# A change to a kernel

A Trainium2 kernel in raw Bass. Each change is traced through the code before it is run; then its result is given, and at the end why.

## The inputs

From the reference program:

~~~python
kernel_name = 'mk_flamingo_gated_d2_seqx_r8_3686c6'
~~~

The reference program's inputs, by name, type and shape:

~~~text
x: float32 [8, 56, 128]
ctx_1024: float32 [8, 1500, 128]
g_xattn: float32 [2]
g_ffn: float32 [2]
L0_ffn_gamma_x: float32 [128]
L0_ffn_gamma_slot: float32 [128]
L0_ffn_slot_embeds: float32 [8, 64, 128]
L0_ffn_w1: float32 [128, 512]
L0_ffn_w2: float32 [512, 128]
L1_xattn_W: float32 [128, 256]
L1_xattn_b: float32 [128]
L1_ffn_W1: float32 [8, 128, 512]
L1_ffn_b1: float32 [8, 512]
L1_ffn_W2: float32 [8, 512, 128]
L1_ffn_b2: float32 [8, 128]
L1_ffn_gate_w: float32 [128, 8]
L1_ffn_gate_b: float32 [8]
L1_ffn_temperature: float32 []
~~~

## The kernel

This version passes the check below. Parts that the changes do not touch are left out, as marked.

~~~python
from contextlib import ExitStack
import concourse.bass as bass
from concourse import mybir
F32 = mybir.dt.float32
BF16 = mybir.dt.bfloat16
I32 = mybir.dt.int32
ALU = mybir.AluOpType
ACT = mybir.ActivationFunctionType
AX = mybir.AxisListType
P = 128
LN_EPS = 1e-5
RMS_EPS = 1e-12
TINY = 1e-37
INF = 1e30
PAD_D2 = 1e35
def gated_stack(nc, x, ctx_in, g_xattn, g_ffn, gamma_x, gamma_slot, slot_embeds, w1, w2, Wc, bc,
                eW1, eb1, eW2, eb2, gate_w, gate_b, temperature, out):
    B, S, D = x.shape
    L = ctx_in.shape[1]
    LPB = P // B
    C = LPB - 1
    N = L // C
    R = N + 1
    STEPS = S + C - 1
    TT = B // 2
    SP = P // 2
    NS, NT, _ = slot_embeds.shape
    SLOTS = NS * NT
    KS = SLOTS // P
    HID = w1.shape[1]
    Q = HID // P
    E = eW1.shape[0]
    assert D == P and C * N == L and B * LPB == P and S <= SP
    LAST_KEY = 4 * L + 8
    assert LAST_KEY < 2 * 8192
    TG = 5
    GPB = C // TG
    NG = B * GPB
    HALVES = ((0, 8), (8, C))
    DG = 5
    DSPANS = [(0, 1), (1, DG)] + [(n, n + DG) for n in range(DG, STEPS, DG)]
    ND = len(DSPANS)
    SPANS = [(DG * n, DG * n + DG) for n in range(STEPS // DG - 1)] + [(STEPS - DG, STEPS - 2), (STEPS - 2, STEPS)]
    NSP = len(SPANS)
    SMALL_AT = 2
    EXIT = 8192.0
    TIE = 2.0 ** -60
    RING = 6
    KEYS_A = 14
    WARM_AT = 8
    KEYS_WARM, MASK_WARM, NORM_WARM = 20, 7, (1, 1, 6)
    TAIL_C = 4
    XT_BANKS = {2: (5, 6, 7, 0), 3: (0, 1, 2, 3), 4: (0, 1, 2, 3)}
    H_BANKS = (5, 6, 7, 4)
    LAST_BANKS = (3, 6, 7, 2)
    START_WARM = 10
    ACT_SQ = 5
    POOL_SQ = 8
    with ExitStack() as stack:
        def sb(name, shape, dt=F32):
            return stack.enter_context(nc.sbuf_tensor(name, shape, dt))
        def sem(name):
            return stack.enter_context(nc.semaphore(name))
        ctx_n = sb("ctx_n", [P, B * C, D])
        region_x = sb("region_x", [P, B * L])
        ctx_t = region_x[:, :].rearrange("p (g n) -> p g n", n=N)
        move_w = region_x[:, 0:STEPS * R // 2].bitcast(BF16).rearrange("p (s n) -> p s n", n=R)
        moves = region_x[:, STEPS * R // 2:STEPS * R // 2 + RING * DG * N].bitcast(BF16)\
            .rearrange("p (h r n) -> p h r n", h=2, r=RING * DG)
        up_r, side_r = moves[:, 0, :, :], moves[:, 1, :, :]
        ew1_s = region_x[:, 7072:7072 + E * HID].rearrange("p (e f) -> p e f", e=E)
        disp_e = region_x[:, 0:KS * B * SP].rearrange("p (k b s) -> p k b s", k=KS, b=B)
        comb_e = region_x[:, 2048:2048 + TT * SLOTS].rearrange("p (t n) -> p t n", t=TT)
        xw_s = region_x[:, 4096:4096 + TT * HID].rearrange("p (t f) -> p t f", t=TT)
        ht_s = region_x[:, 0:2 * Q * B * SP].rearrange("p (r q n) -> p r q n", r=2, q=Q)
        region_d = sb("region_d", [P, STEPS * P])
# ... lines 77 to 79 left out
        acc_t = region_d[:, 0:B * SP]
        part_t = region_d[:, 1024:1024 + 2 * B * SP].rearrange("p (r n) -> p r n", r=2)
        wt_b = region_d[:, 4096:4096 + E * B * S].rearrange("p (e n) -> p e n", e=E)
        wt_t = region_d[0:E, 512:512 + TT * P]
        disp_t = region_d[:, 0:TT * SLOTS].rearrange("p (t n) -> p t n", t=TT)
        comb_t = region_d[:, 2048:2048 + KS * B * SP].rearrange("p (k n) -> p k n", k=KS)
        NHR = 4
# ... lines 87 to 93 left out
        wt_rows = nc.dram_tensor("wt_rows", (E, B * S), F32).ap()
        x_s = sb("x_s", [P, TT, D])
# ... lines 96 to 107 left out
        ident = sb("ident", [P, P])
# ... lines 109 to 127 left out
        row4b = sb("row4b", [P, C])
        csum_g = sb("csum_g", [P, B, GPB])
        csum = sb("csum", [P, B])
        csum_b = sb("csum_b", [P, B, SP])
        gx_b = sb("gx_b", [P, 2])
        gf_b = sb("gf_b", [P, 2])
        tgx = sb("tgx", [P, 2])
        tgf = sb("tgf", [P, 2])
        tgr = sb("tgr", [P, TT])
        gam_x = sb("gam_x", [P, 1])
        gam_s = sb("gam_s", [P, 1])
        se_n = sb("se_n", [P, KS, D])
        se_sq = sb("se_sq", [P, KS])
        se_r = sb("se_r", [P, KS])
        se_t = sb("se_t", [P, SLOTS])
        w1_s = sb("w1_s", [P, HID])
        w2_s = sb("w2_s", [P, Q, D])
        wc_n = sb("wc_n", [P, 2, D])
        wc_t = sb("wc_t", [P, 2, D])
        bc_s = sb("bc_s", [1, D])
        b1_n = sb("b1_n", [E * Q, P])
        b1_t = sb("b1_t", [P, E * Q])
        b2_s = sb("b2_s", [E, D])
        gw_s = sb("gw_s", [P, E])
        gb_b = sb("gb_b", [P, E])
        temp_s = sb("temp_s", [P, 1])
        rtemp = sb("rtemp", [P, 1])
        d_max = sb("d_max", [P, KS, B])
        d_sum = sb("d_sum", [P, KS, B])
        d_inv = sb("d_inv", [P, KS, B])
        c_nmax = sb("c_nmax", [P, TT])
        c_sum = sb("c_sum", [P, TT])
        c_inv = sb("c_inv", [P, TT])
        gates = sb("gates", [P, TT, E])
        top = sb("top", [P, TT, 8])
        top_i = sb("top_i", [P, TT, 8], mybir.dt.uint32)
        top_f = sb("top_f", [P, TT, 2])
        e_iota = sb("e_iota", [P, E])
        gdiff = sb("gdiff", [P, TT])
        gexp = sb("gexp", [P, TT])
        gden = sb("gden", [P, TT])
        wgt = sb("wgt", [P, 2, TT])
        wt1 = sb("wt1", [P, TT, E])
        wt2 = sb("wt2", [P, TT, E])
        wt = sb("wt", [P, TT, E])
        ps = stack.enter_context(nc.psum_tensor("ps", [P, 8, 512], F32))
# ... lines 174 to 184 left out
        dve_c = sem("dve_c")
# ... lines 186 to 190 left out
        small_ps = sem("small_ps")
        small_up = sem("small_up")
# ... lines 193 to 228 left out
        lc_exp = sem("lc_exp")
        d_inv_up = sem("d_inv_up")
        disp_ps = sem("disp_ps")
        disp_up = sem("disp_up")
        comb_ps = sem("comb_ps")
        comb_up = sem("comb_up")
        h_ps = sem("h_ps")
        h_up = sem("h_up")
        z_up = sem("z_up")
        y_ps = sem("y_ps")
        y_up = sem("y_up")
        hy_used = sem("hy_used")
        f0_ps = sem("f0_ps")
        f0_used = sem("f0_used")
        xa_ps = sem("xa_ps")
        g_ps = sem("g_ps")
        gd_up = sem("gd_up")
        ge_up = sem("ge_up")
        wt_up = sem("wt_up")
        wtt_ps = sem("wtt_ps")
        wtt_up = sem("wtt_up")
        b2_ps = sem("b2_ps")
        eh_ps = sem("eh_ps")
        eh_up = sem("eh_up")
        eo_ps = sem("eo_ps")
        eo_up = sem("eo_up")
        fin_up = sem("fin_up")
        wt_in = [sem(f"wt_in{e}") for e in range(E)]
        wt_out = sem("wt_out")
        fin_ps = sem("fin_ps")
        pads2 = sem("pads2")
        aa_pool = sem("aa_pool")
        sq_up = sem("sq_up")
        aa_act = sem("aa_act")
        under_up = sem("under_up")
        acc_up = sem("acc_up")
        se_sum = sem("se_sum")
        se_root = sem("se_root")
        g_in = sem("g_in")
        se_in = sem("se_in")
        w12_in = sem("w12_in")
        relu_up = sem("relu_up")
        def bank(i):
            return ps[:, i, :]
        keys_b = bank(0)[:, 0:B * (S + 1)].rearrange("p (b s) -> p b s", b=B)
        keys_u = bank(6)[:, 0:B * (S + 1)].rearrange("p (b s) -> p b s", b=B)
        def tokens(ap):
            return ap.rearrange("p (b s) -> p b s", b=B)[:, :, 0:S]
        def lane(b, c):
            return LPB * b + 1 + c
        QUARTER = N // 32 * 32
        def ring(s):
            return s % (RING * DG)
        def spread(at, steps):
            return bank(at)[:, 0:steps * N].rearrange("p (s n) -> p s n", n=N)
        def diagonal(b, c0, c1, row0, row1):
            base = prod[row0:row1, c0, lane(b, c0):lane(b, c0) + 1]
            return bass.AP(tensor=base.tensor, offset=base.offset,
                           ap=[list(base.ap[0]), [P + 1, c1 - c0], [P, S]])
        SMALL_ALL = 16 * 9
        CONSTS = 6
        SIGN_LAG, EXIT_LAG, WEIGH_LAG = 4, 5, 6
        Z_BANKS, W_BANKS = (3, 4), (6, 7)
        def slot_tile(n):
            return n // (2 * KS), n % 2, n // 2 % KS
        block = stack.enter_context(nc.Block())
        @block.sync
        def _(sp):
            sp.wait_ge(zeroed, 1)
            for h in range(2):
                sp.dma_start(x_s[SP * h:SP * h + S, :, :],
                             x[h::2, :, :].rearrange("t s d -> s t d")).then_inc(x_in, 16)
            for b in range(B):
                src = ctx_in[b, :, :].rearrange("(c p) d -> p c d", p=N)
                size = C // len(ctx_part[b])
                for j, part in enumerate(ctx_part[b]):
                    for p0, p1 in ((0, 96), (96, N)):
                        sp.dma_start(ctx_n[p0:p1, C * b + size * j:C * b + size * (j + 1), :],
                                     src[p0:p1, size * j:size * (j + 1), :]).then_inc(part, 16)
                if b == 1:
                    sp.dma_start(se_n[:, :, :], slot_embeds.rearrange("e t d -> (e t) d").rearrange("(k p) d -> p k d", p=P))\
                       .then_inc(se_in, 16)
            sp.dma_start(w1_s[:, :], w1).then_inc(w12_in, 16)
            sp.dma_start(w2_s[:, :, :], w2.rearrange("(q p) d -> p q d", p=P)).then_inc(w12_in, 16)
            sp.dma_start(gx_b[:, :], g_xattn.unsqueeze(0).to_broadcast([P, 2])).then_inc(g_in, 16)
            sp.dma_start(gf_b[:, :], g_ffn.unsqueeze(0).to_broadcast([P, 2])).then_inc(g_in, 16)
            for dst, src in (
                (wc_n[:, :, :], Wc.rearrange("e (h d) -> e h d", h=2)),
                (b1_n[:, :], eb1.rearrange("e (q p) -> (e q) p", p=P)),
                (gam_x[:, :], gamma_x.unsqueeze(1)),
                (gam_s[:, :], gamma_slot.unsqueeze(1)),
                (bc_s[:, :], bc.unsqueeze(0)),
                (b2_s[:, :], eb2),
                (gw_s[:, :], gate_w),
                (gb_b[:, :], gate_b.unsqueeze(0).to_broadcast([P, E])),
                (temp_s[:, :], temperature.unsqueeze(0).to_broadcast([P, 1])),
            ):
                sp.dma_start(dst, src).then_inc(small_in, 16)
            sp.wait_ge(prod_ps, 2 * B)
            sp.dma_start(ew1_s, eW1.rearrange("e d f -> d e f")).then_inc(ew1_in, 16)
            sp.wait_ge(gap_up, STEPS)
            sp.wait_ge(u_up, STEPS)
            sp.dma_start(ew2_s, eW2.rearrange("e (q p) d -> p e q d", p=P)).then_inc(ew2_in, 16)
            sp.wait_ge(wtt_up, 1)
            sp.dma_start(wt_rows.rearrange("e (b s) -> e b s", b=B), tokens(wt_t[:, :])).then_inc(wt_out, 16)
            sp.wait_ge(wt_out, 16)
            for e in range(E):
                sp.dma_start(wt_b[:, e, :], wt_rows[e:e + 1, :].to_broadcast([P, B * S])).then_inc(wt_in[e], 16)
            for t in range(0, TT, 2):
                sp.wait_ge(fin_up, t + 2)
                for h in range(2):
                    sp.dma_start(out[2 * t + h:2 * t + 4:2, :, :].rearrange("t s d -> s t d"),
                                 x_s[SP * h:SP * h + S, t:t + 2, :]).then_inc(out_done, 16)
            sp.wait_ge(out_done, 16 * TT)
        @block.gpsimd
        def _(pool):
            g = nc.gpsimd
            g.memset(eps[:, :], LN_EPS).then_inc(consts, 1)
            g.memset(ident[:, :], 0.0).then_inc(consts, 1)
            g.memset(ones[:, :], 1.0).then_inc(consts, 1)
            pool.wait_ge(consts, 3)
            g.affine_select(out=ident[:, :], in_=ident[:, :], compare_op=ALU.not_equal, fill=1.0, base=0,
                            pattern=[[-1, P]], channel_multiplier=1).then_inc(consts, 1)
            g.iota(lane_i[:, :], pattern=[[0, 1]], base=0, channel_multiplier=1).then_inc(consts, 1)
            g.iota(key_row[:, :], pattern=[[4, N]], base=4 - 4 * N, channel_multiplier=0,
                   allow_small_or_imprecise_dtypes=True).then_inc(consts, 1)
            g.memset(prod[:, 0:C - 1, :], PAD_D2).then_inc(pads, 1)
            g.memset(prod[:, S:STEPS, :], PAD_D2).then_inc(pads, 1)
            g.memset(prod[:, C - 1:S, 0:P:LPB], PAD_D2).then_inc(pads, 1)
            g.memset(turn[:, :], 0.0).then_inc(pads, 1)
            g.memset(tiny[:, :], TINY).then_inc(pads2, 1)
            g.memset(lane_sel[:, :], 0.0).then_inc(pads, 1)
            pool.wait_ge(pads, 5)
            g.affine_select(out=turn[:, :], in_=turn[:, :], compare_op=ALU.not_equal, fill=1.0, base=0,
                            pattern=[[-1, N]], channel_multiplier=1).then_inc(pads, 1)
            pool.wait_ge(pads, 6)
            g.affine_select(out=turn[:, :], in_=turn[:, :], compare_op=ALU.not_equal, fill=1.0, base=-N,
                            pattern=[[0, N]], channel_multiplier=1).then_inc(pads, 1)
            g.affine_select(out=lane_sel[:, :], in_=lane_sel[:, :], compare_op=ALU.not_equal, fill=1.0,
                            base=-1, pattern=[[-LPB, B]], channel_multiplier=1).then_inc(pads2, 1)
            g.iota(nrow4[:, :], pattern=[[-4 * N, C]], base=-4, channel_multiplier=-4,
                   allow_small_or_imprecise_dtypes=True).then_inc(pads2, 1)
            g.iota(row4b[:, :], pattern=[[4 * N, C]], base=6, channel_multiplier=4,
                   allow_small_or_imprecise_dtypes=True).then_inc(pads2, 1)
            g.iota(e_iota[:, :], pattern=[[1, E]], base=0, channel_multiplier=0,
                   allow_small_or_imprecise_dtypes=True).then_inc(pads2, 1)
            for b in range(B):
                for part in ctx_part[b]:
                    pool.wait_ge(part, 32)
                if b >= 2:
                    pool.wait_ge(aa_pool, b - 1)
                if b >= 1:
                    pool.wait_ge(sq_up, b)
                rows = ctx_n[0:N, C * b + ACT_SQ:C * b + ACT_SQ + POOL_SQ, :]
                g.tensor_tensor(squares[0:N, b % 2, :, :], rows, rows, ALU.mult).then_inc(sq_up, 1)
            pool.wait_ge(prod_ps, 2 * B)
            g.memset(move_w[:, :, 0:1], 0.0).then_inc(own_side, 1)
            pool.wait_ge(dist_ps, ND)
            g.memset(mask[0:N, :, :, S:SP], 0.0).then_inc(pads2, 1)
            pool.wait_ge(exp_ps, 2 * TT)
            g.memset(disp_e[:, :, :, S:SP], 0.0).then_inc(pads2, 1)
            pool.wait_ge(hy_used, B * KS)
            pool.wait_ge(f0_used, TT)
            for dst in (acc_t, part_t[:, (E - 1) % 2, :]):
                g.memset(dst.rearrange("p (b s) -> p b s", b=B)[:, :, S:SP], 0.0).then_inc(pads2, 1)
        @block.scalar
        def _(act):
            a = nc.scalar
            def roots(n, h):
                pair = slice(2 * h, 2 * h + 2)
                act.wait_ge(var_up, 4 * (n - 1) + 2 * h + 2)
                if n == 2:
                    a.activation(vr[:, 0, pair], mv[:, pair, 1], ACT.Sqrt)
                a.activation(vr[:, 1, pair], mv[:, pair, 1], ACT.Sqrt, bias=eps[:, 0:1]).then_inc(root_up, 1)
            def tokens_out(n, t, scale=1.0):
                act.wait_ge(xt_ps, TT * (n - 1) + t + 1)
                a.activation(xt_s[:, t * P:(t + 1) * P], bank(XT_BANKS[n][t])[:, 0:P], ACT.Copy,
                             scale=scale).then_inc(xt_up, 1)
            act.wait_ge(consts, 4)
            for i, scale in enumerate((1.0, TIE, EXIT, -1.0)):
                a.activation(scaled_i[:, i, :], ident[:, :], ACT.Copy, scale=scale).then_inc(scaled_i_up, 1)
            roots(1, 0)
            roots(1, 1)
            nsq = [0]
            def context_out(k):
                act.wait_ge(ctx_ps, k + 1)
                a.activation(region_x[:, k * TG * N:(k + 1) * TG * N], bank(k % 3)[:, 0:TG * N], ACT.Copy,
                             accum_out=csum_g[:, k // GPB, k % GPB:k % GPB + 1]).then_inc(ctx_up, 1)
            def norms(b, chunks):
                for c in chunks:
                    if nsq[0] >= 2:
                        act.wait_ge(aa_act, nsq[0] - 1)
                    a.activation(junk_a[0:N, nsq[0] % 2, :], ctx_n[0:N, C * b + c, :], ACT.Square,
                                 accum_out=aa_n[0:N, lane(b, c):lane(b, c) + 1]).then_inc(aa_act, 1)
                    nsq[0] += 1
            for k in range(GPB):
                context_out(k)
            act.wait_ge(xt_ps, TT)
            a.activation(xt_s[:, :], bank(6), ACT.Copy, scale=-2.0).then_inc(xt_up, 1)
            a.activation(xsq_s[:, :], bank(6), ACT.Square).then_inc(xt_up, 1)
            norms(0, range(2))
            context_out(GPB)
            act.wait_ge(bb_ps, 1)
            a.activation(bb_s[:, :, :].rearrange("p b s -> p (b s)"), bank(6), ACT.Copy).then_inc(bb_up, 1)
            norms(0, range(2, ACT_SQ))
            norms(1, range(0, ACT_SQ, GPB))
# ... lines 435 to 440 left out
            for n in range(WEIGH_LAG + NSP):
# ... lines 442 to 451 left out
                if 0 <= n - SIGN_LAG < NSP:
                    m = n - SIGN_LAG
                    s0, s1 = SPANS[m]
                    act.wait_ge(gap_up, s1)
                    rows = side_r[:, ring(s0):ring(s0) + s1 - s0, :]
                    a.activation(rows, rows, ACT.Sign, bias=tiny[:, 0:1]).then_inc(sign_up, 1)
                if 0 <= n - EXIT_LAG < NSP:
                    m = n - EXIT_LAG
                    s0, s1 = SPANS[m]
                    act.wait_ge(exit_ps, m + 1)
                    a.activation(up_r[:, ring(s0):ring(s0) + s1 - s0, :], spread(Z_BANKS[m % 2], s1 - s0),
                                 ACT.Sign).then_inc(exit_up, 1)
                if 0 <= n - WEIGH_LAG < NSP:
                    m = n - WEIGH_LAG
                    s0, s1 = SPANS[m]
                    act.wait_ge(weigh_ps, m + 1)
                    a.activation(move_w[:, s0:s1, 1:R], spread(W_BANKS[m % 2], s1 - s0),
                                 ACT.Copy, bias=-EXIT).then_inc(weigh_up, 1)
                if n == SMALL_AT:
                    act.wait_ge(small_ps, 1)
                    a.activation(wc_t[:, :, :].rearrange("p h d -> p (h d)"), bank(7)[:, 0:2 * D], ACT.Copy).then_inc(small_up, 1)
                    a.activation(b1_t[:, :], bank(7)[:, 2 * D:2 * D + E * Q], ACT.Copy).then_inc(small_up, 1)
                    act.wait_ge(small_ps, 2)
                    a.activation(se_t[:, :], bank(5), ACT.Copy, scale=gam_s[:, 0:1]).then_inc(small_up, 1)
            act.wait_ge(keys_up, STEPS - KEYS_A + 1)
            for b in range(B):
                last = a.activation(keys_x[:, b, KEYS_A:S + 1], keys[:, KEYS_A:S + 1], ACT.Copy,
                                    scale=lane_sel[:, b:b + 1])
            last.then_inc(keys_a, 1)
            act.wait_ge(g_in, 32)
            a.activation(tgx[:, :], gx_b[:, :], ACT.Tanh).then_inc(tg_up, 1)
            a.activation(tgf[:, :], gf_b[:, :], ACT.Tanh).then_inc(tg_up, 1)
            act.wait_ge(pads2, 6)
            act.wait_ge(kb_ps, 1)
            for c in range(C):
                if c >= 2:
                    act.wait_ge(mask_up, c - 1)
                a.activation(under[0:N, c % 2, :, :], keys_u[0:N, :, 1:S + 1], ACT.Relu,
                             bias=nrow4[0:N, c:c + 1]).then_inc(under_up, 1)
            roots(2, 0)
            tokens_out(2, 0, gam_x[:, 0:1])
            tokens_out(2, 1, gam_x[:, 0:1])
            roots(2, 1)
            def xw_out(t):
                act.wait_ge(xw_ps, t + 1)
                a.activation(xw_s[:, t, :], bank(1 + t), ACT.Copy).then_inc(xw_up, 1)
            xw_out(0)
            xw_out(1)
# ... lines 500 to 510 left out
            for t in range(TT):
                act.wait_ge(disp_ps, t + 1)
                a.activation(disp_t[:, t, :], bank(XT_BANKS[2][t]), ACT.Copy).then_inc(disp_up, 1)
            act.wait_ge(d_inv_up, 1)
            for n in range(B * KS):
# ... lines 516 to 529 left out
            for n in range(E * Q):
# ... lines 531 to 537 left out
                a.activation(tokens(ht_s[:, e % 2, q, :]), bank(n % 3)[:, 0:B * S].rearrange("p (b s) -> p b s", b=B),
                             ACT.Gelu, bias=b1_t[:, n:n + 1]).then_inc(eh_up, 1)
        @block.tensor
        def _(pe):
            T = nc.tensor
            pe.wait_ge(consts, 4)
            def keep_warm(times, free_bank=7):
                for _ in range(times):
                    T.matmul(bank(free_bank)[:, 0:P], ones[:, :], ident[:, :], start=True, stop=True)
            def transpose_tokens(n, t):
                pe.wait_ge(xn_up, TT * (n - 1) + t + 1)
                to, at = (6, t * P) if n == 1 else (XT_BANKS[n][t], 0)
                T.transpose(bank(to)[:, at:at + P], xn_s[:, t, :], ident[:, :]).then_inc(xt_ps, 1)
            def query_norms():
                pe.wait_ge(xt_up, 2)
                T.matmul(bank(6), ones[:, :], xsq_s[:, :], start=True, stop=True).then_inc(bb_ps, 1)
            def transpose_ctx(k):
                pe.wait_ge(ctx_part[0][k] if k < GPB else ctx_part[k // GPB][0], 32)
                if k >= 3:
                    pe.wait_ge(ctx_up, k - 2)
                for i in range(TG):
                    last = T.transpose(bank(k % 3)[:, i * N:(i + 1) * N], ctx_n[0:N, TG * k + i, :],
                                       ident[0:N, 0:N])
                last.then_inc(ctx_ps, 1)
            def products(n):
                b, h = divmod(n, 2)
                c0, c1 = HALVES[h]
                pe.wait_ge(ctx_up, GPB * b + (c1 + TG - 1) // TG)
                if n >= 3:
                    pe.wait_ge(prod_up, n - 2)
                for c in range(c0, c1):
                    last = T.matmul(bank(3 + n % 3)[0:N, (c - c0) * S:(c - c0 + 1) * S], ctx_t[:, C * b + c, :],
                                    xt_s[:, SP * b:SP * b + S], start=True, stop=True)
                last.then_inc(prod_ps, 1)
            def weights_by_feature():
                pe.wait_ge(small_in, SMALL_ALL)
                for h in range(2):
                    T.transpose(bank(7)[:, h * D:(h + 1) * D], wc_n[:, h, :], ident[:, :])
                T.transpose(bank(7)[:, 2 * D:2 * D + E * Q], b1_n[:, :], ident[0:E * Q, 0:E * Q]).then_inc(small_ps, 1)
                pe.wait_ge(se_up, KS)
                pe.wait_ge(prod_up, 2 * B)
                for k in range(KS):
                    last = T.transpose(bank(5)[:, k * P:(k + 1) * P], se_n[:, k, :], ident[:, :])
                last.then_inc(small_ps, 1)
            keep_warm(START_WARM)
            for k in range(GPB):
                transpose_ctx(k)
            for t in range(TT):
                transpose_tokens(1, t)
            pe.wait_ge(xt_up, 1)
            for b in range(1, B):
                transpose_ctx(GPB * b)
                products(2 * b - 2)
                if b == 1:
                    query_norms()
                transpose_ctx(GPB * b + 1)
                products(2 * b - 1)
                transpose_ctx(GPB * b + 2)
            products(2 * B - 2)
            products(2 * B - 1)
            pe.wait_ge(prod_up, 2 * B)
            pe.wait_ge(pads, 7)
            def exits(m):
                s0, s1 = SPANS[m]
                at = slice(ring(s0), ring(s0) + s1 - s0)
                pe.wait_ge(sign_up, m + 1)
                pe.wait_ge(u_up, s1)
                if m >= 2:
                    pe.wait_ge(exit_up, m - 1)
                T.matmul(spread(Z_BANKS[m % 2], s1 - s0), scaled_i[:, 1, :], side_r[:, at, :], start=True, stop=False)
                T.matmul(spread(Z_BANKS[m % 2], s1 - s0), scaled_i[:, 0, :], up_r[:, at, :],
                         start=False, stop=True).then_inc(exit_ps, 1)
            def weighed(m):
                s0, s1 = SPANS[m]
                at = slice(ring(s0), ring(s0) + s1 - s0)
                if m == 0:
                    pe.wait_ge(small_up, 3)
                if m >= 2:
                    pe.wait_ge(weigh_up, m - 1)
                T.matmul(spread(W_BANKS[m % 2], s1 - s0), scaled_i[:, 3, :], side_r[:, at, :], start=True, stop=False)
                pe.wait_ge(exit_up, m + 1)
                T.matmul(spread(W_BANKS[m % 2], s1 - s0), scaled_i[:, 2, :], up_r[:, at, :],
                         start=False, stop=True).then_inc(weigh_ps, 1)
            pe.wait_ge(scaled_i_up, 4)
            for n in range(WEIGH_LAG + NSP):
                if n < ND:
# ... lines 624 to 626 left out
                    for s in range(s0, s1):
                        last = T.matmul(bank(n % 3)[:, (s - s0) * N:(s - s0 + 1) * N], prod[0:R, s, :], turn[0:R, :],
                                        start=True, stop=True)
                    last.then_inc(dist_ps, 1)
                if n == SMALL_AT:
                    weights_by_feature()
# ... lines 633 to 638 left out
            for dst in (keys_u, keys_b):
                T.matmul(dst[0:N, :, KEYS_A:S + 1], ones[:, 0:N], keys_x[:, :, KEYS_A:S + 1], start=True, stop=True)
            pe.wait_ge(small_up, 3)
            pe.wait_ge(keys_up, STEPS - WARM_AT)
            keep_warm(KEYS_WARM)
            pe.wait_ge(keys_z, 1)
            for dst in (keys_u, keys_b):
                T.matmul(dst[0:N, :, 0:KEYS_A], ones[:, 0:N], keys_x[:, :, 0:KEYS_A],
                         start=True, stop=True).then_inc(kb_ps, 1)
            keep_warm(MASK_WARM)
            def aligned(t, h, c):
                return T.matmul(ps[SP * h:SP * h + SP, 1 + t, 0:D], mask[0:N, c, 2 * t + h, :],
                                ctx_n[0:N, C * (2 * t + h) + c, :], start=(c == 0), stop=(c == C - 1))
# ... lines 652 to 657 left out
            for t in range(TT):
                for c in range(C - TAIL_C, C):
                    for h in range(2):
                        last = aligned(t, h, c)
                        if c == C - 1:
                            last.then_inc(exp_ps, 1)
            pe.wait_ge(w12_in, 32)
            def xw_product(t):
                pe.wait_ge(xt_up, 2 + t + 1)
                T.matmul(bank(1 + t), xt_s[:, t * P:(t + 1) * P], w1_s[:, :], start=True, stop=True).then_inc(xw_ps, 1)
            keep_warm(NORM_WARM[0])
            for h in range(2):
                transpose_tokens(2, 2 * h)
                transpose_tokens(2, 2 * h + 1)
                if h == 0:
                    xw_product(0)
                    xw_product(1)
            pe.wait_ge(small_up, 3)
            pe.wait_ge(xt_up, 2 + TT)
            for k in range(KS):
                T.matmul(bank(XT_BANKS[2][k])[:, 0:B * S], se_t[:, k * P:(k + 1) * P], tokens(xt_s[:, :]),
                         start=True, stop=True).then_inc(ld_ps, 1)
            xw_product(2)
            xw_product(3)
            for t in range(TT):
                pe.wait_ge(xw_up, t + 1)
                T.matmul(bank(1 + t), xt_s[:, t * P:(t + 1) * P], se_t[:, :], start=True, stop=True).then_inc(lc_ps, 1)
            pe.wait_ge(ld_exp, KS)
            pe.wait_ge(pads2, 7)
            for t in range(TT):
                for k in range(KS):
                    last = T.transpose(bank(XT_BANKS[2][t])[:, k * P:(k + 1) * P],
                                       disp_e[:, k, 2 * t:2 * t + 2, :].rearrange("p h s -> p (h s)"), ident[:, :])
                last.then_inc(disp_ps, 1)
            pe.wait_ge(lc_exp, TT)
            for k in range(KS):
                for t in range(TT):
                    last = T.transpose(bank(1 + k)[:, t * P:(t + 1) * P], comb_e[:, t, k * P:(k + 1) * P], ident[:, :])
                last.then_inc(comb_ps, 1)
            def hidden(n):
                t, h, k = slot_tile(n)
                if k == 0 and h == 0:
                    pe.wait_ge(disp_up, TT if n == 0 else t + 1)
                if n == 3:
                    pe.wait_ge(comb_up, KS)
                if n >= 4:
                    pe.wait_ge(h_up, n - 3)
                T.matmul(bank(H_BANKS[n % 4]), disp_t[SP * h:SP * h + S, t, k * P:(k + 1) * P],
                         xw_s[SP * h:SP * h + S, t, :], start=True, stop=True).then_inc(h_ps, 1)
            def combined(n):
                t, h, k = slot_tile(n)
                pe.wait_ge(h_up, n + 1)
                if k == 0 and h == 0:
                    pe.wait_ge(comb_up, KS)
                    if t >= 2:
                        pe.wait_ge(z_up, t - 1)
                at = SP * (2 * t + h)
                last = T.matmul(ps[SP * h:SP * h + SP, t % 2, :], comb_t[:, k, at:at + SP], h_s[:, n % NHR, :],
                                start=(k == 0), stop=(k == KS - 1))
                last.then_inc(hy_used, 1)
            pe.wait_ge(xw_up, TT)
            def by_hidden(t):
                pe.wait_ge(z_up, t + 1)
                if t >= 1:
                    pe.wait_ge(y_up, t)
                for q in range(Q):
                    last = T.transpose(bank(2)[:, q * P:(q + 1) * P], z_s[:, q * P:(q + 1) * P], ident[:, :])
                last.then_inc(y_ps, 1)
            def second_layer(t):
                pe.wait_ge(y_up, t + 1)
                if t >= 1:
                    pe.wait_ge(f0_used, t)
                for q in range(Q):
                    last = T.matmul(bank(3)[:, 0:D], y_t[:, q, t * P:(t + 1) * P], w2_s[:, q, :],
                                    start=(q == 0), stop=(q == Q - 1))
                last.then_inc(f0_ps, 1)
            for n in range(0, B * KS + 2, 2):
                if n < B * KS:
# ... lines 736 to 745 left out
            def mean_and_bias(t):
                dst = bank(4 + t)[:, 0:D]
                T.matmul(dst, csum_b[:, 2 * t:2 * t + 2, :].rearrange("p h s -> p (h s)"), wc_t[:, 1, :],
                         start=True, stop=False)
                T.matmul(dst, ones[0:1, :], bc_s[0:1, :], start=False, stop=False)
            def token_part(t):
                pe.wait_ge(xt_up, 2 + TT + t + 1)
                T.matmul(bank(4 + t)[:, 0:D], xt_s[:, t * P:(t + 1) * P], wc_t[:, 0, :],
                         start=False, stop=True).then_inc(xa_ps, 1)
            pe.wait_ge(small_up, 2)
            pe.wait_ge(csum_up, 1)
            mean_and_bias(0)
# ... lines 758 to 775 left out
            def expert_hidden(e):
                if e == 0:
                    pe.wait_ge(ew1_in, 16)
                for q in range(Q):
                    n = e * Q + q
                    if n >= 3:
                        pe.wait_ge(eh_up, n - 2)
                    T.matmul(bank(n % 3)[:, 0:B * S], ew1_s[:, e, q * P:(q + 1) * P], tokens(xt_s[:, :]),
                             start=True, stop=True).then_inc(eh_ps, 1)
            def expert_out(e):
                if e == 0:
                    pe.wait_ge(ew2_in, 16)
                if e >= 2:
                    pe.wait_ge(eo_up, e - 1)
                for q in range(Q):
                    pe.wait_ge(eh_up, Q * e + q + 1)
                    if e == E - 1 and q == Q - 1:
                        sums_turned()
                    last = T.matmul(bank(4 + e % 2)[:, 0:B * S], ew2_s[:, e, q, :], tokens(ht_s[:, e % 2, q, :]),
                                    start=(q == 0), stop=(q == Q - 1))
                last.then_inc(eo_ps, 1)
            def sums_turned():
                pe.wait_ge(pads2, 9)
                pe.wait_ge(acc_up, E)
                for t in range(TT):
                    T.matmul(bank(LAST_BANKS[t])[:, 0:D], acc_t[:, t * P:(t + 1) * P], ident[:, :],
                             start=True, stop=False)
            def last_turned():
                pe.wait_ge(pads2, 9)
                for t in range(TT):
                    pe.wait_ge(eo_up, E + t // 2)
                    T.matmul(bank(LAST_BANKS[t])[:, 0:D], part_t[:, (E - 1) % 2, t * P:(t + 1) * P], ident[:, :],
                             start=False, stop=True).then_inc(fin_ps, 1)
            def weights_by_expert():
                pe.wait_ge(wt_up, 1)
                for t in range(TT):
                    last = T.transpose(bank(7)[0:E, t * P:(t + 1) * P], wt[:, t, :], ident[:, :])
                last.then_inc(wtt_ps, 1)
            def second_biases():
                pe.wait_ge(wtt_up, 1)
                T.matmul(bank(3)[:, 0:B * S], b2_s[:, :], tokens(wt_t[:, :]), start=True, stop=True).then_inc(b2_ps, 1)
            def gate_logits():
                for t in range(TT):
                    dst = bank(6)[:, t * E:(t + 1) * E]
                    last = T.matmul(dst, xt_s[:, t * P:(t + 1) * P], gw_s[:, :], start=True, stop=True)
                last.then_inc(g_ps, 1)
            expert_hidden(0)
            gate_logits()
            for e in range(E):
                if e + 1 < E:
                    expert_hidden(e + 1)
                if e == 1:
                    weights_by_expert()
                expert_out(e)
                if e == 1:
                    second_biases()
            last_turned()
        @block.vector
        def _(dve):
            v = nc.vector
            done = [0]
            def link(ins):
                done[0] += 1
                ins.then_inc(dve_c, 1)
                dve.wait_ge(dve_c, done[0])
            def mark(ins):
                done[0] += 1
                ins.then_inc(dve_c, 1)
            def variances(h):
                pair = (2 * h, 2 * h + 1)
                dve.wait_ge(dve_c, done[0])
                for t in pair:
                    mark(v.bn_stats(stats[:, t, :], x_s[:, t, :]))
                dve.wait_ge(dve_c, done[0])
                for t in pair:
                    v.bn_aggr(mv[:, t, :], stats[:, t, :]).then_inc(var_up, 1)
            def normalise(n, h):
# ... lines 853 to 861 left out
                for t in (2 * h, 2 * h + 1):
                    v.tensor_scalar(xn_s[:, t, :], x_s[:, t, :], mv[:, t, 0:1], fac[:, t:t + 1],
                                    ALU.subtract, ALU.mult).then_inc(xn_up, 1)
            v.memset(x_s[:, :, :], 0.0).then_inc(zeroed, 1)
            dve.wait_ge(consts, CONSTS)
            link(v.tensor_scalar(lane_m[:, :], lane_i[:, :], LPB - 1, None, ALU.bitwise_and))
# ... lines 868 to 874 left out
            v.tensor_scalar(keys[:, STEPS:STEPS + 1], lane_f[:, :], 0.0, float(LAST_KEY),
                            ALU.is_gt, ALU.mult).then_inc(keys_up, 1)
            dve.wait_ge(x_in, 32)
            variances(0)
# ... lines 879 to 882 left out
            def square_sums(b):
                for part in ctx_part[b]:
                    dve.wait_ge(part, 32)
                for c in range(ACT_SQ + POOL_SQ, C):
                    if nsq[0] >= 2:
                        dve.wait_ge(aa_up, nsq[0] - 1)
                    v.tensor_tensor_reduce(junk_v[0:N, nsq[0] % 2, :], ctx_n[0:N, C * b + c, :],
                                           ctx_n[0:N, C * b + c, :], 1.0, 0.0, ALU.mult, ALU.add,
                                           aa_n[0:N, lane(b, c):lane(b, c) + 1]).then_inc(aa_up, 1)
                    nsq[0] += 1
            def store_products(b):
                dve.wait_ge(bb_rows, b + 1)
                dve.wait_ge(aa_act, ACT_SQ * (b + 1))
                dve.wait_ge(aa_up, (C - ACT_SQ - POOL_SQ) * (b + 1))
                dve.wait_ge(aa_pool, b + 1)
                for h, (c0, c1) in enumerate(HALVES):
                    n = 2 * b + h
                    dve.wait_ge(prod_ps, n + 1)
                    v.tensor_tensor(diagonal(b, c0, c1, 0, N),
                                    bank(3 + n % 3)[0:N, 0:(c1 - c0) * S].rearrange("p (c s) -> p c s", s=S),
                                    aa_n[0:N, lane(b, c0):lane(b, c1), None].to_broadcast([N, c1 - c0, S]),
                                    ALU.add).then_inc(prod_up, 1)
            def add_squares(b):
                dve.wait_ge(sq_up, b + 1)
                v.tensor_reduce(aa_n[0:N, lane(b, ACT_SQ):lane(b, ACT_SQ + POOL_SQ)], squares[0:N, b % 2, :, :],
                                AX.X, ALU.add).then_inc(aa_pool, 1)
            def norm_rows(b):
                if b == 0:
                    dve.wait_ge(bb_up, 1)
                    dve.wait_ge(pads, 5)
                v.tensor_copy(diagonal(b, 0, C, QUARTER, R),
                              bb_s[QUARTER:R, b:b + 1, 0:S].to_broadcast([R - QUARTER, C, S])).then_inc(bb_rows, 1)
            def slot_sums():
                dve.wait_ge(se_in, 16)
                for k in range(KS):
                    if k >= 2:
                        dve.wait_ge(dve_c, done[0] - 1)
                    mark(v.tensor_tensor_reduce(junk_v[:, k % 2, :], se_n[:, k, :], se_n[:, k, :], 1.0, 0.0,
                                                ALU.mult, ALU.add, se_sq[:, k:k + 1]))
                dve.wait_ge(dve_c, done[0])
                v.tensor_scalar(se_r[:, :], se_sq[:, :], 1.0 / D, None, ALU.mult).then_inc(se_sum, 1)
            def slots_normalised():
                dve.wait_ge(se_root, 1)
                link(v.tensor_scalar(se_r[:, :], se_r[:, :], RMS_EPS / D ** 0.5, None, ALU.max))
                link(v.reciprocal(se_r[:, :], se_r[:, :]))
                for k in range(KS):
                    v.tensor_scalar(se_n[:, k, :], se_n[:, k, :], se_r[:, k:k + 1], None, ALU.mult).then_inc(se_up, 1)
            square_sums(0)
            norm_rows(0)
# ... lines 932 to 943 left out
            def ring_free(s):
                for n in range(RING, NSP):
                    if s == SPANS[n][0]:
                        dve.wait_ge(weigh_ps, n - RING + 1)
            def side(s):
                v.tensor_tensor(side_r[:, ring(s), :], cost[:, s, 1:R], cost[:, s, 0:N],
                                ALU.subtract).then_inc(gap_up, 1)
            def above(s):
                v.tensor_tensor(up_r[:, ring(s), :], cost[:, s + 1, 0:N], m_s[:, s % 3, :],
                                ALU.subtract).then_inc(u_up, 1)
# ... lines 954 to 975 left out
            for s in range(STEPS - 1, -1, -1):
# ... lines 977 to 979 left out
                v.scalar_tensor_tensor(below[:, i % 2, 1:R], key4[:, :], keys[:, s + 1:s + 2], key4[:, :],
                                       ALU.is_lt, ALU.mult).then_inc(below_up, 1)
                for n in range(NSP):
                    if s == SPANS[n][1] - 1:
                        dve.wait_ge(weigh_up, n + 1)
                dve.wait_ge(below_up, i + 1)
                v.tensor_tensor_reduce(hit[:, i % 2, :], below[:, i % 2, :], move_w[:, s, :], 1.0, 0.0,
                                       ALU.add, ALU.max, keys[:, s:s + 1]).then_inc(keys_up, 1)
            dve.wait_ge(keys_up, STEPS + 1)
            v.tensor_tensor(keys_x[:, :, 0:KEYS_A], keys[:, None, 0:KEYS_A].to_broadcast([P, B, KEYS_A]),
                            lane_sel[:, :, None].to_broadcast([P, B, KEYS_A]), ALU.mult).then_inc(keys_z, 1)
            dve.wait_ge(pads2, 6)
            dve.wait_ge(kb_ps, 2)
            for c in range(C):
# ... lines 994 to 1015 left out
            for t in range(TT):
                dve.wait_ge(lc_ps, t + 1)
                v.tensor_reduce(c_nmax[:, t:t + 1], bank(1 + t), AX.X, ALU.max, negate=True).then_inc(lc_max, 1)
            for k in range(KS):
                dve.wait_ge(ld_exp, k + 1)
                mark(v.tensor_reduce(d_sum[:, k, :], disp_e[:, k, :, 0:S], AX.X, ALU.add))
            dve.wait_ge(dve_c, done[0])
            v.reciprocal(d_inv[:, :, :], d_sum[:, :, :]).then_inc(d_inv_up, 1)
            for k in range(KS):
# ... lines 1025 to 1029 left out
            def add_soft(t):
                dve.wait_ge(f0_ps, t + 1)
                v.scalar_tensor_tensor(x_s[:, t, :], bank(3)[:, 0:D], tgr[:, t:t + 1], x_s[:, t, :],
                                       ALU.mult, ALU.add).then_inc(f0_used, 1)
                dve.wait_ge(f0_used, t + 1)
            for t in range(TT):
# ... lines 1036 to 1060 left out
            link(v.tensor_scalar(gates[:, :, :], gates[:, :, :], rtemp[:, 0:1], None, ALU.mult))
            for t in range(TT):
                mark(v.max(top[:, t, :], gates[:, t, :]))
            dve.wait_ge(dve_c, done[0])
            v.tensor_tensor(gdiff[:, :], top[:, :, 1], top[:, :, 0], ALU.subtract).then_inc(gd_up, 1)
            for t in range(TT):
                mark(v.max_index(top_i[:, t, :], top[:, t, :], gates[:, t, :]))
            dve.wait_ge(dve_c, done[0])
            mark(v.tensor_copy(top_f[:, :, :], top_i[:, :, 0:2]))
            dve.wait_ge(ge_up, 1)
            link(v.tensor_scalar(gden[:, :], gexp[:, :], 1.0, None, ALU.add))
            link(v.reciprocal(wgt[:, 0, :], gden[:, :]))
            link(v.tensor_tensor(wgt[:, 1, :], wgt[:, 0, :], gexp[:, :], ALU.mult))
            for t in range(TT):
                for j, dst in ((0, wt1), (1, wt2)):
                    mark(v.tensor_scalar(dst[:, t, :], e_iota[:, :], top_f[:, t, j:j + 1], wgt[:, j, t:t + 1],
                                         ALU.is_equal, ALU.mult))
            dve.wait_ge(dve_c, done[0])
            v.tensor_tensor(wt[:, :, :], wt1[:, :, :], wt2[:, :, :], ALU.add).then_inc(wt_up, 1)
            dve.wait_ge(wtt_ps, 1)
            v.tensor_copy(wt_t[:, :], bank(7)[0:E, :]).then_inc(wtt_up, 1)
            def weigh_part(e, b0, b1):
                v.tensor_tensor(part_t[:, e % 2, :].rearrange("p (b s) -> p b s", b=B)[:, b0:b1, 0:S],
                                bank(4 + e % 2)[:, b0 * S:b1 * S].rearrange("p (b s) -> p b s", s=S),
                                wt_b[:, e, b0 * S:b1 * S].rearrange("p (b s) -> p b s", s=S),
                                ALU.mult).then_inc(eo_up, 1)
            dve.wait_ge(b2_ps, 1)
            v.tensor_copy(tokens(acc_t), bank(3)[:, 0:B * S].rearrange("p (b s) -> p b s", b=B)).then_inc(acc_up, 1)
            for e in range(E - 1):
                dve.wait_ge(eo_ps, e + 1)
                dve.wait_ge(wt_in[e], 16)
                if e >= 2:
                    dve.wait_ge(acc_up, e)
                weigh_part(e, 0, B)
                dve.wait_ge(eo_up, e + 1)
                dve.wait_ge(acc_up, e + 1)
                v.tensor_tensor(tokens(acc_t), tokens(acc_t), tokens(part_t[:, e % 2, :]), ALU.add).then_inc(acc_up, 1)
            dve.wait_ge(eo_ps, E)
            dve.wait_ge(wt_in[E - 1], 16)
            weigh_part(E - 1, 0, B // 2)
            weigh_part(E - 1, B // 2, B)
            for t in range(TT):
                dve.wait_ge(fin_ps, t + 1)
                v.scalar_tensor_tensor(x_s[:, t, :], bank(LAST_BANKS[t])[:, 0:D], tgf[:, 1:2], x_s[:, t, :],
                                       ALU.mult, ALU.add).then_inc(fin_up, 1)
_INS = ['x', 'ctx_1024', 'g_xattn', 'g_ffn', 'L0_ffn_gamma_x', 'L0_ffn_gamma_slot', 'L0_ffn_slot_embeds',
        'L0_ffn_w1', 'L0_ffn_w2', 'L1_xattn_W', 'L1_xattn_b', 'L1_ffn_W1', 'L1_ffn_b1', 'L1_ffn_W2', 'L1_ffn_b2',
        'L1_ffn_gate_w', 'L1_ffn_gate_b', 'L1_ffn_temperature']
def kernel(**inputs):
    import numpy as _np
    import concourse.bacc as _bacc
    from concourse import mybir as _mybir
    from concourse.bass_utils import run_bass_kernel_spmd as _run
    nc = _bacc.Bacc("TRN2", target_bir_lowering=False, num_devices=1)
    arrays, args = {}, []
    for name in _INS:
        a = _np.ascontiguousarray(inputs[name])
        if a.ndim == 0:
            a = a.reshape(1)
        arrays[f"in_{name}_dram"] = a
        args.append(nc.dram_tensor(f"in_{name}_dram", a.shape, _mybir.dt.from_np(a.dtype), kind="ExternalInput").ap())
    shape = inputs['x'].shape
    out = nc.dram_tensor("out_0_dram", tuple(shape), _mybir.dt.float32, kind="ExternalOutput").ap()
    gated_stack(nc, *args, out)
    r = _run(nc, [arrays], core_ids=[0])
    return r.results[0]["out_0_dram"]
~~~

## The check

Each version is built for the chip and then run in the instruction-level simulator with its race detector on. The run must end, and the outputs must be finite and agree with the reference within bounds. A version can fail by a data race, a semaphore race, a deadlock, NaN or inf, wrong values, a read of memory that it has not written, or a refusal by the build. The simulator fills memory that was never written with NaN and refuses most reads of bytes that still belong to an earlier tile.

## Change 1, to the kernel above

~~~diff
--- before.py
+++ after.py
@@ -52,7 +52,7 @@
     TAIL_C = 4
     XT_BANKS = {2: (5, 6, 7, 0), 3: (0, 1, 2, 3), 4: (0, 1, 2, 3)}
     H_BANKS = (5, 6, 7, 4)
-    LAST_BANKS = (3, 6, 7, 2)
+    LAST_BANKS = (6, 7)
     START_WARM = 10
     ACT_SQ = 5
     POOL_SQ = 8
@@ -146,7 +146,8 @@
         wc_t = sb("wc_t", [P, 2, D])
         bc_s = sb("bc_s", [1, D])
         b1_n = sb("b1_n", [E * Q, P])
-        b1_t = sb("b1_t", [P, E * Q])
+        b12_t = sb("b12_t", [P, E * Q + E])
+        b1_t, b2_t = b12_t[:, 0:E * Q], b12_t[:, E * Q:E * Q + E]
         b2_s = sb("b2_s", [E, D])
         gw_s = sb("gw_s", [P, E])
         gb_b = sb("gb_b", [P, E])
@@ -247,7 +248,7 @@
         wt_up = sem("wt_up")
         wtt_ps = sem("wtt_ps")
         wtt_up = sem("wtt_up")
-        b2_ps = sem("b2_ps")
+        sums_ps = sem("sums_ps")
         eh_ps = sem("eh_ps")
         eh_up = sem("eh_up")
         eo_ps = sem("eo_ps")
@@ -470,7 +471,7 @@
                 if n == SMALL_AT:
                     act.wait_ge(small_ps, 1)
                     a.activation(wc_t[:, :, :].rearrange("p h d -> p (h d)"), bank(7)[:, 0:2 * D], ACT.Copy).then_inc(small_up, 1)
-                    a.activation(b1_t[:, :], bank(7)[:, 2 * D:2 * D + E * Q], ACT.Copy).then_inc(small_up, 1)
+                    a.activation(b12_t[:, :], bank(7)[:, 2 * D:2 * D + E * Q + E], ACT.Copy).then_inc(small_up, 1)
                     act.wait_ge(small_ps, 2)
                     a.activation(se_t[:, :], bank(5), ACT.Copy, scale=gam_s[:, 0:1]).then_inc(small_up, 1)
             act.wait_ge(keys_up, STEPS - KEYS_A + 1)
@@ -573,7 +574,8 @@
                 pe.wait_ge(small_in, SMALL_ALL)
                 for h in range(2):
                     T.transpose(bank(7)[:, h * D:(h + 1) * D], wc_n[:, h, :], ident[:, :])
-                T.transpose(bank(7)[:, 2 * D:2 * D + E * Q], b1_n[:, :], ident[0:E * Q, 0:E * Q]).then_inc(small_ps, 1)
+                T.transpose(bank(7)[:, 2 * D:2 * D + E * Q], b1_n[:, :], ident[0:E * Q, 0:E * Q])
+                T.transpose(bank(7)[:, 2 * D + E * Q:2 * D + E * Q + E], b2_s[:, :], ident[0:E, 0:E]).then_inc(small_ps, 1)
                 pe.wait_ge(se_up, KS)
                 pe.wait_ge(prod_up, 2 * B)
                 for k in range(KS):
@@ -796,24 +798,20 @@
                 last.then_inc(eo_ps, 1)
             def sums_turned():
                 pe.wait_ge(pads2, 9)
-                pe.wait_ge(acc_up, E)
+                pe.wait_ge(acc_up, E - 2)
                 for t in range(TT):
-                    T.matmul(bank(LAST_BANKS[t])[:, 0:D], acc_t[:, t * P:(t + 1) * P], ident[:, :],
-                             start=True, stop=False)
+                    last = T.transpose(bank(3)[:, t * P:(t + 1) * P], acc_t[:, t * P:(t + 1) * P], ident[:, :])
+                last.then_inc(sums_ps, 1)
             def last_turned():
-                pe.wait_ge(pads2, 9)
                 for t in range(TT):
                     pe.wait_ge(eo_up, E + t // 2)
-                    T.matmul(bank(LAST_BANKS[t])[:, 0:D], part_t[:, (E - 1) % 2, t * P:(t + 1) * P], ident[:, :],
-                             start=False, stop=True).then_inc(fin_ps, 1)
+                    T.transpose(bank(LAST_BANKS[t // 2])[:, t % 2 * P:(t % 2 + 1) * P],
+                                part_t[:, (E - 1) % 2, t * P:(t + 1) * P], ident[:, :]).then_inc(fin_ps, 1)
             def weights_by_expert():
                 pe.wait_ge(wt_up, 1)
                 for t in range(TT):
                     last = T.transpose(bank(7)[0:E, t * P:(t + 1) * P], wt[:, t, :], ident[:, :])
                 last.then_inc(wtt_ps, 1)
-            def second_biases():
-                pe.wait_ge(wtt_up, 1)
-                T.matmul(bank(3)[:, 0:B * S], b2_s[:, :], tokens(wt_t[:, :]), start=True, stop=True).then_inc(b2_ps, 1)
             def gate_logits():
                 for t in range(TT):
                     dst = bank(6)[:, t * E:(t + 1) * E]
@@ -827,8 +825,6 @@
                 if e == 1:
                     weights_by_expert()
                 expert_out(e)
-                if e == 1:
-                    second_biases()
             last_turned()
         @block.vector
         def _(dve):
@@ -1079,30 +1075,36 @@
             v.tensor_tensor(wt[:, :, :], wt1[:, :, :], wt2[:, :, :], ALU.add).then_inc(wt_up, 1)
             dve.wait_ge(wtt_ps, 1)
             v.tensor_copy(wt_t[:, :], bank(7)[0:E, :]).then_inc(wtt_up, 1)
-            def weigh_part(e, b0, b1):
-                v.tensor_tensor(part_t[:, e % 2, :].rearrange("p (b s) -> p b s", b=B)[:, b0:b1, 0:S],
-                                bank(4 + e % 2)[:, b0 * S:b1 * S].rearrange("p (b s) -> p b s", s=S),
-                                wt_b[:, e, b0 * S:b1 * S].rearrange("p (b s) -> p b s", s=S),
-                                ALU.mult).then_inc(eo_up, 1)
-            dve.wait_ge(b2_ps, 1)
-            v.tensor_copy(tokens(acc_t), bank(3)[:, 0:B * S].rearrange("p (b s) -> p b s", b=B)).then_inc(acc_up, 1)
+            def weigh_part(e, dst, b0, b1):
+                v.scalar_tensor_tensor(dst.rearrange("p (b s) -> p b s", b=B)[:, b0:b1, 0:S],
+                                       bank(4 + e % 2)[:, b0 * S:b1 * S].rearrange("p (b s) -> p b s", s=S),
+                                       b2_t[:, e:e + 1],
+                                       wt_b[:, e, b0 * S:b1 * S].rearrange("p (b s) -> p b s", s=S),
+                                       ALU.add, ALU.mult).then_inc(eo_up, 1)
+            dve.wait_ge(small_up, 2)
             for e in range(E - 1):
                 dve.wait_ge(eo_ps, e + 1)
                 dve.wait_ge(wt_in[e], 16)
-                if e >= 2:
-                    dve.wait_ge(acc_up, e)
-                weigh_part(e, 0, B)
-                dve.wait_ge(eo_up, e + 1)
-                dve.wait_ge(acc_up, e + 1)
-                v.tensor_tensor(tokens(acc_t), tokens(acc_t), tokens(part_t[:, e % 2, :]), ALU.add).then_inc(acc_up, 1)
+                if e >= 3:
+                    dve.wait_ge(acc_up, e - 2)
+                weigh_part(e, acc_t if e == 0 else part_t[:, e % 2, :], 0, B)
+                if e >= 1:
+                    dve.wait_ge(eo_up, e + 1)
+                    if e >= 2:
+                        dve.wait_ge(acc_up, e - 1)
+                    v.tensor_tensor(tokens(acc_t), tokens(acc_t), tokens(part_t[:, e % 2, :]), ALU.add).then_inc(acc_up, 1)
+            dve.wait_ge(sums_ps, 1)
+            x_all = x_s[:, :, :].rearrange("p t d -> p (t d)")
+            mark(v.scalar_tensor_tensor(x_all, bank(3), tgf[:, 1:2], x_all, ALU.mult, ALU.add))
             dve.wait_ge(eo_ps, E)
             dve.wait_ge(wt_in[E - 1], 16)
-            weigh_part(E - 1, 0, B // 2)
-            weigh_part(E - 1, B // 2, B)
+            weigh_part(E - 1, part_t[:, (E - 1) % 2, :], 0, B // 2)
+            weigh_part(E - 1, part_t[:, (E - 1) % 2, :], B // 2, B)
+            dve.wait_ge(dve_c, done[0])
             for t in range(TT):
                 dve.wait_ge(fin_ps, t + 1)
-                v.scalar_tensor_tensor(x_s[:, t, :], bank(LAST_BANKS[t])[:, 0:D], tgf[:, 1:2], x_s[:, t, :],
-                                       ALU.mult, ALU.add).then_inc(fin_up, 1)
+                v.scalar_tensor_tensor(x_s[:, t, :], bank(LAST_BANKS[t // 2])[:, t % 2 * P:t % 2 * P + D], tgf[:, 1:2],
+                                       x_s[:, t, :], ALU.mult, ALU.add).then_inc(fin_up, 1)
 _INS = ['x', 'ctx_1024', 'g_xattn', 'g_ffn', 'L0_ffn_gamma_x', 'L0_ffn_gamma_slot', 'L0_ffn_slot_embeds',
         'L0_ffn_w1', 'L0_ffn_w2', 'L1_xattn_W', 'L1_xattn_b', 'L1_ffn_W1', 'L1_ffn_b1', 'L1_ffn_W2', 'L1_ffn_b2',
         'L1_ffn_gate_w', 'L1_ffn_gate_b', 'L1_ffn_temperature']
~~~

### Trace

1. Hunks in order.
- `LAST_BANKS` shrinks from (3, 6, 7, 2) to (6, 7).
- SBUF `b1_t` becomes `b12_t`, E columns wider, with views `b1_t` and `b2_t`.
- Semaphore `b2_ps` is replaced by `sums_ps`.
- The ScalarE copy out of bank 7 is E columns wider.
- PE adds a transpose of `b2_s` into bank 7.
- `sums_turned` waits `acc_up` E-2 and transposes `acc_t` into bank 3. `last_turned` transposes `part_t` into banks 6 and 7, two tokens tiles per bank.
- `second_biases` and its call go.
- VectorE: `weigh_part` adds `b2_t` before the weight, `acc_t` is first written by e = 0, and bank 3 is added to all of `x_s` at once. The final loop reads half-banks of 6 and 7.

2. Numbers. `bank(6)` copied whole into `xt_s` gives TT·128 = 512, so TT = 4, B = 8, SP = 64. `w1` filling a bank gives HID = 512, Q = 4. E is taken as 8: `L1_ffn_W1` is [8, 128, 512], and the region offset 7072 + 4096 for `ew1_s` is consistent with it. Then `b12_t` has 32 + 8 = 40 columns; bank 7 is used to column 256 + 40 = 296 of 512. SBUF grows by about 32 bytes per partition.

3. Who writes `b2_t`? `T.transpose(bank(7)[:, 2 * D + E * Q:...], b2_s[:, :], ident[0:E, 0:E])` gives [128, 8] from [8, 128]. `b2_s` is one of the nine `small_in` transfers, awaited by `pe.wait_ge(small_in, SMALL_ALL)`. The `small_ps` increment now sits on the last of the transposes, and matmuls complete in program order (the Trainium skill, "TensorE: Matmul & The Clock Gate"). ScalarE raises `small_up` to 2 after copying all 40 columns, and VectorE has `dve.wait_ge(small_up, 2)`. The bytes are there before e = 0.

4. Are the `weigh_part` operands legal? `in0` is PSUM, `in1` is `wt_b` in SBUF, and the scalar is a [P, 1] SBUF pointer. That is one PSUM tensor input. The features lie on the partitions of both the expert output and `b2_t`, so (output + bias)·weight summed over experts equals the old sum with the biases added separately.

5. `acc_t` and `part_t` by trips.
- e = 0 writes `acc_t`, `eo_up` 1.
- e = 1 writes slot 1, `eo_up` 2; the wait for 2 covers both writes; the add makes `acc_up` 1.
- e = 2 writes slot 0 for the first time, waits `eo_up` 3 and `acc_up` 1, adds, `acc_up` 2.
- e = 3 waits `acc_up` 1, the add that read slot 1.
- e = 6 waits `acc_up` 4, the e = 4 reader of slot 0, and its add makes `acc_up` 6.
- e = 7 writes slot 1, last read at `acc_up` 5. `sums_ps` comes after `pe.wait_ge(acc_up, E - 2)`, which is 6, so this is closed.

6. Does the earlier first write of `acc_t` hit `disp_t`, which shares region_d columns 0:512? The write follows `dve.wait_ge(eo_ps, 1)`, and `hidden` precedes `expert_out` on PE. The printed `hy_used` chain also lies earlier. The pads S:SP are disjoint columns, and `sums_turned` keeps `pe.wait_ge(pads2, 9)`. The same wait removed from `last_turned` is covered, because `sums_turned` runs earlier on the same PE queue.

7. Could PE and VectorE hang on each other at the end? `sums_turned` is reached inside `expert_out(7)`, before its last matmul, and needs `acc_up` 6. The e = 6 trip needs `eo_ps` 7, issued earlier by PE. VectorE waits `sums_ps`, then `eo_ps` 8, and PE supplies both in that order. `last_turned` needs `eo_up` 8, 8, 9, 9; seven increments plus two give 9. No cycle. The open accumulation group in bank 5 is not disturbed by transposes into bank 3.

8. Removed waits: `wtt_up` on PE and `b2_ps` on VectorE. Bank 7 was read by the `wt_t` copy. Its completion passes through `wtt_up`, SP, `wt_in` and `eo_up` before PE writes bank 7 again. Bank 6's gate logits are consumed before the linked `gates` chain. Bank 3 was read by `add_soft`, which waits `f0_used`; the waits for its later `XT_BANKS` readers are partly left out, and nothing is concluded about them.

9. The wide addition: `x_all` is [128, 512] and bank 3 holds tile t at t·128, so the layout matches. The in-place write is marked, and `dve.wait_ge(dve_c, done[0])` stands before the final reads of `x_s`. That closes the read-after-write.

10. Final loop against banks 6 and 7. On PE, t = 0 and t = 1 both wait only `eo_up` 8:
`T.transpose(bank(LAST_BANKS[t // 2])[:, t % 2 * P:...]...).then_inc(fin_ps, 1)`.
t = 0 writes bank 6 columns 0:128 and makes `fin_ps` 1; t = 1 then writes bank 6 columns 128:256 with no wait on VectorE. VectorE has `dve.wait_ge(fin_ps, 1)` and reads bank 6 columns 0:128. Is there another wait that puts this read after the t = 1 write? The VectorE waits before it are `sums_ps`, `eo_ps` 8, `wt_in` and `dve_c`; none follows the second transpose. The reverse order has none either: PE never waits on `fin_up`. So PE may write bank 6 while VectorE reads it, in all quadrants.

11. Do disjoint columns excuse it? The Trainium skill, page "PSUM — Partial Sum Buffer", says no: a TensorE write and a VectorE read on one bank and quadrant collide whatever the columns, and the guard must be by bank. The old code had four distinct banks, so each `fin_ps` count released a bank that PE had finished with. Bank 7 repeats the pattern: t = 2 makes `fin_ps` 3 and t = 3 writes bank 7 while the t = 2 read may run.

12. Is the overlap only theoretical? After `eo_up` 8, VectorE still runs the second half `weigh_part`, a few hundred nanoseconds, and PE runs two fp32 transposes in that time. The t = 1 transpose may finish before the read or may overlap it. The margin is timing alone; nothing in the code fixes it.

13. Weighing. Values, the counts of `acc_up` and `eo_up`, operand rules and initialisation close. The remaining fault is the unordered pair in bank 6, then bank 7, between `last_turned` and the final VectorE loop. The bytes are disjoint, so a check by bytes or by actual overlap could let it through; a check by bank should report it. The forecast is a PSUM bank conflict, reported as a data race.

Verdict before the run: it fails with a data race (chance of passing: 36 in 100).

### Result

The version failed with a data race.

~~~text
PsumBankConflict: PSUM bank conflict (core 0): DVE READ(ps) and the earlier PE WRITE(ps) both use PSUM bank 6, partitions 0-31, and nothing orders them: the earlier instruction is PE instruction #794 and engine DVE is only synchronized with PE instructions through #793.
Prior Instruction I-1937 :  PE Matmult wait:S[eo_up]>=8 out=[dt.float32@ps_set+3200:[[4096, 128], [1, 128]]] in=[dt.float32@ident_set:[[128, 128], [1, 128]], dt.float32@region_d_set+1664:[[8960, 128], [1, 128]]] start_tensor_calc=True stop_tensor_calc=True is_transpose=True tile_size=(128, 128) tile_position=(0, 0)  update:S[fin_ps]++1
Current Instruction I-3379 : DVE TensorScalarPtr wait:S[fin_ps]>=1 out=[dt.float32@x_s_set:[[512, 128], [1, 128]]] in=[dt.float32@ps_set+3072:[[4096, 128], [1, 128]], dt.float32@tgf_set+1:[[2, 128], [1, 1]], dt.float32@x_s_set:[[512, 128], [1, 128]]] op0=AluOpType.mult reverse0=False op1=AluOpType.add reverse1=False apply_transpose=False is_tensor_scalar_addr=False is_scalar_tensor_tensor=True is_tensor_tensor_scan=False negate_second_output=False  update:S[fin_up]++1
~~~

## Trying a fix

Steps 10 and 11 found this. DVE I-3379 waits `fin_ps` >= 1 and reads bank 6; PE I-1937, the t = 1 transpose (#794), writes bank 6 at +3200, while DVE knows PE only through #793. Bank 7 repeats it at t = 2, 3.

~~~diff
--- before.py
+++ after.py
@@ -1103,5 +1103,5 @@
             dve.wait_ge(dve_c, done[0])
             for t in range(TT):
-                dve.wait_ge(fin_ps, t + 1)
+                dve.wait_ge(fin_ps, t // 2 * 2 + 2)
                 v.scalar_tensor_tensor(x_s[:, t, :], bank(LAST_BANKS[t // 2])[:, t % 2 * P:t % 2 * P + D], tgf[:, 1:2],
                                        x_s[:, t, :], ALU.mult, ALU.add).then_inc(fin_up, 1)
~~~

The waits become 2, 2, 4, 4, so both transposes into bank 6, then both into bank 7, finish before VectorE reads that bank. PE raises `fin_ps` to 4 and needs only `eo_up` 9 for it, issued before the loop, so no deadlock arises. No space is added. The remaining risk is a fault later in the last loop or in the values, which the stopped run had not reached. Chance of passing: 93 in 100.

The patched version passed the check.

The run confirms that the even waits 2, 2, 4, 4 order each read after both transposes into its bank; the patched version was not run on a chip. The patch cures the fault and keeps the whole change. The overlaps that it rules out, of the tile 0 read with the t = 1 transpose and of the tile 2 read with t = 3, are the fault itself. One bank per tile in `LAST_BANKS`, with the `t // 2` indices changed to match, would be another mend.

## Why change 1 failed

The deciding rule comes from both the message and the Trainium skill (PSUM page): guard by bank and quadrant, even when columns are disjoint. Before the change, (3, 6, 7, 2) gave each tile its own bank, so a count of one released a finished bank.

On a chip an overlap in time raises `PSUM_COLLISION` and mostly corrupts the read, by the same page. Whether this schedule would overlap is not run.

The trace in hindsight. The forecast before the first run was right, and steps 10 and 11 decided it. E = 8 from step 2 is confirmed by `eo_up` >= 8 at t = 1. Step 8 on bank 6's gate logits rests partly on left-out lines, as does its open remark on bank 3. The durations in step 12 are an estimate; no run shows them. The result settles the doubt of step 13: the checker compares banks and order, so disjoint bytes do not excuse the pair. The second pair named, in bank 7, is not reached by the message; the same changed line orders it in the patched version, so no run tested it alone.

To carry over. When a change packs several PE outputs into one PSUM bank but keeps a semaphore count per output, check each read against every PE write to the same bank and quadrant, whatever the columns: the write must have finished before the reader's wait passes, or it must itself wait until the read is done.
